# Respacing the feature rows over all 128 partitions, with a contiguous stationary-operand buffer and output stores split in three

A Trainium2 kernel in raw Bass, reviewed for correctness before it was run.

## The reference

~~~python
import numpy as np
import jax
import jax.numpy as jnp
def _softmax(x, axis=-1):
    return jax.nn.softmax(x, axis=axis)
def _gelu(x):
    return jax.nn.gelu(x, approximate=True)
def _silu(x):
    return jax.nn.silu(x)
def _sigmoid(x):
    return jax.nn.sigmoid(x)
def _layernorm(x, axis=-1, eps=1e-05):
    m = jnp.mean(x, axis=axis, keepdims=True)
    v = jnp.var(x, axis=axis, keepdims=True)
    return (x - m) / jnp.sqrt(v + eps)
def _scatter_add(tgt, idx, src, axis=0):
    return tgt.at[idx].add(src)
def _segment_sum(src, seg, n):
    return jax.ops.segment_sum(src, seg, n)
kernel_name = 'mk_rec_standalone_d1_rec_r8_f1486a'
def setup_inputs(seed: int=0):
    np.random.seed(seed)
    _w = jnp.asarray
    def _rec_inputs():
        import jax
        import jax.numpy as jnp
        _rk = jax.random.key(seed)
        r_feature = -0.0002422 + 0.999987 * jax.random.normal(jax.random.fold_in(_rk, 1), (2048, 200, 64), jnp.float32)
        return r_feature
    r_feature = _rec_inputs()
    def _L0_rec_setup():
        import jax, jax.numpy as jnp
        import numpy as np
        B, F, E = (256, 200, 64)
        key = jax.random.key(seed)
        k1, k2 = jax.random.split(key)
        feature = jax.random.normal(k1, (B, F, E), dtype=jnp.float32)
        weight = 0.01 * jax.random.normal(k2, (F, E, E), dtype=jnp.float32)
        return {'feature': feature, 'weight': weight}
    _L0_rec_all = _L0_rec_setup()
    _L0_rec_in = {k: v for k, v in _L0_rec_all.items() if k in ('weight',)}
    del _L0_rec_all
    return {'r_feature': r_feature, 'L0_rec_weight': _L0_rec_in['weight']}
def reference(r_feature, L0_rec_weight):
    import jax
    import jax.numpy as jnp
    def _L0_rec_ref(feature, weight):
        import jax, jax.numpy as jnp
        import numpy as np
        B, F, E = (256, 200, 64)
        bilinear = jnp.einsum('bie,ied->bid', feature, weight)
        out = jnp.einsum('bid,bjd->bij', bilinear, feature)
        return out
    y = _L0_rec_ref(r_feature, L0_rec_weight)
    return y
_drawn_inputs = setup_inputs
def setup_inputs(seed=0):
    import zlib
    import numpy as np
    out = dict(_drawn_inputs(seed))
    spreads = {}
    factors = {}
    for name, (base, spread) in spreads.items():
        noise = np.random.default_rng([zlib.crc32(name.encode()), seed]).standard_normal(out[name].shape)
        drawn = base * np.exp(spread * noise) if base else spread * noise
        out[name] = jnp.asarray(drawn.astype(out[name].dtype))
    for name, factor in factors.items():
        out[name] = (out[name] * factor).astype(out[name].dtype)
    return out
~~~

## The kernel before

This version passed the check below.

~~~python
from contextlib import ExitStack
import concourse.bass as bass
from concourse import mybir
from concourse.alu_op_type import AluOpType as ALU
F32 = mybir.dt.float32
def feature_interaction(nc, feature, weight, out):
    B, F, E = feature.shape
    NB = 128
    BLOCKS = B // NB
    FH = F // 2
    C = 4
    R = 4
    LINES = FH // C
    GROUPS = [8] * (FH // 8) + [FH % 8]
    NG = len(GROUPS)
    QUADS = NB // R
    PB = 2
    SETS_B = NB // PB
    XSLOTS = 4
    TILES = 3
    OSLOTS = 12
    WSLOTS = 4
    FA = FH // 16 * 16
    assert 2 * E == 128 and B % NB == 0 and FH % 8 == C and R == 2 * PB
    assert PB * F <= 512 and OSLOTS % 2 == 0
    feature_v = feature.rearrange("b f e -> b (f e)")
    weight_v = weight.rearrange("(m h) e d -> h e m d", h=2)
    out_v = out.rearrange("b (m h) j -> m b (h j)", h=2)
    transposed_at = {4 * u + 4 + 2 * (u // 6): u for u in range(1, NG)}
    weighed_at = {s + 2: u for s, u in transposed_at.items()}
    weighed_at[4] = 0
    transposed_at[SETS_B - 2] = NG
    assert all(s >= 2 * min(2 * u + 1, LINES - 1) + 1 for s, u in weighed_at.items())
    ctx = ExitStack()
    with ctx:
        def sbuf(name, shape):
            return ctx.enter_context(nc.sbuf_tensor(name, shape, F32))
        def sem(name):
            return ctx.enter_context(nc.semaphore(name))
        w = sbuf("w", [128, FH, E])
        ident = sbuf("ident", [128, 128])
        x = sbuf("x", [128, XSLOTS, 16 * E])
        xt = sbuf("xt", [128, QUADS, QUADS, C, R])
        bl = sbuf("bl", [128, NB, NB])
        win = sbuf("win", [128, WSLOTS, R, F + 1])
        staging = sbuf("staging", [FH, OSLOTS, PB, 2, F])
        ps = [ctx.enter_context(nc.psum_tensor(f"ps{q}", [128, 2, 512], F32)) for q in range(TILES)]
        made = ctx.enter_context(nc.psum_tensor("made", [128, 2, 512], F32))
        w_loaded = [sem(f"w_loaded{i}") for i in range(NG)]
        x_loaded = [sem(f"x_loaded{i}") for i in range(XSLOTS)]
        ident_zero = sem("ident_zero")
        ident_ready = sem("ident_ready")
        transposed = sem("transposed")
        xt_stored = sem("xt_stored")
        bilinear_done = sem("bilinear_done")
        bl_stored = sem("bl_stored")
        own_filled = sem("own_filled")
        win_filled = sem("win_filled")
        scores_done = sem("scores_done")
        staged_act = sem("staged_act")
        staged_dve = sem("staged_dve")
        out_written = [sem(f"out_written{i}") for i in range(OSLOTS)]
        rest_written = [sem(f"rest_written{i}") for i in range(OSLOTS // 2)]
        block = ctx.enter_context(nc.Block())
        def transpose_tile(n, u):
            tile = ps[0] if n == 0 and u % 2 else made
            cells = tile[:].rearrange("p l (k c r) -> p l k c r", c=C, r=R)
            return cells[:, 0:GROUPS[u] // C]
        def bilinear_tile(n, u):
            return ps[1 + u % 2] if n == 0 else made
        def line_of_xt(n, t):
            return xt[:, t, :, :, :] if n % 2 == 0 else xt[:, :, t, :, :]
        def group_of_xt(n, u):
            lines = slice(2 * u, 2 * u + GROUPS[u] // C)
            if n % 2 == 0:
                return xt[:, lines].rearrange("p l k c r -> p k l (c r)")
            return xt[:, :, lines].rearrange("p k l c r -> p k l (c r)")
        def quad_of_xt(n, k):
            return xt[:, 0:LINES, k, :, :] if n % 2 == 0 else xt[:, k, 0:LINES, :, :]
        def group_of_bl(n, u):
            if n % 2 == 0:
                return bl[:, 8 * u:8 * u + GROUPS[u], :]
            return bl[:, :, 8 * u:8 * u + GROUPS[u]]
        def rows_of_bl(n, b):
            return bl[:, 0:FH, b] if n % 2 == 0 else bl[:, b, 0:FH]
        def wait_staged(engine, s):
            if s % 2 == 0:
                engine.wait_ge(staged_act, s // 2 + 1)
            else:
                engine.wait_ge(staged_dve, s // 2 + 1)
        @block.sync
        def _(sp):
            def load_x(at):
                n, u = at // NG, at % NG
                if at >= XSLOTS:
                    sp.wait_ge(transposed, at - XSLOTS + 1)
                size = 2 * E * GROUPS[u]
                sp.dma_start(x[:, at % XSLOTS, 0:size],
                             feature_v[n * NB:(n + 1) * NB, 16 * E * u:16 * E * u + size]
                             ).then_inc(x_loaded[at % XSLOTS], 16)
            def load_w(u):
                ms = slice(8 * u, 8 * u + GROUPS[u])
                for h in range(2):
                    sp.dma_start(w[64 * h:64 * h + 64, ms, :], weight_v[h, :, ms, :]).then_inc(w_loaded[u], 16)
            def store(s):
                slot = s % OSLOTS
                wait_staged(sp, s)
                sp.dma_start(out_v[0:FA, PB * s:PB * (s + 1), :], staging[0:FA, slot]
                             ).then_inc(out_written[slot], 16)
            for u in range(NG + 1 + XSLOTS):
                if u < NG:
                    load_w(u)
                load_x(u)
            for n in range(BLOCKS):
                for s in range(SETS_B):
                    store(n * SETS_B + s)
                    if s in transposed_at:
                        at = (n + 1) * NG + transposed_at[s] + XSLOTS
                        if at < BLOCKS * NG:
                            load_x(at)
            for slot in range(OSLOTS):
                uses = (BLOCKS * SETS_B - slot + OSLOTS - 1) // OSLOTS
                sp.wait_ge(out_written[slot], 16 * uses)
                if slot % 2:
                    sp.wait_ge(rest_written[slot // 2], 16 * uses)
        @block.gpsimd
        def _(pool):
            nc.gpsimd.memset(ident[:], 0.0).then_inc(ident_zero, 1)
            pool.wait_ge(ident_zero, 1)
            nc.gpsimd.affine_select(out=ident[:], in_=ident[:], compare_op=ALU.not_equal, fill=1.0,
                                    base=0, pattern=[[-1, 128]], channel_multiplier=1
                                    ).then_inc(ident_ready, 1)
            def store_rest(s):
                slot = s % OSLOTS
                wait_staged(pool, s - 1)
                wait_staged(pool, s)
                nc.gpsimd.dma_start(out_v[FA:FH, PB * (s - 1):PB * (s + 1), :],
                                    staging[FA:FH, slot - 1:slot + 1].rearrange("p s b h j -> p (s b) (h j)")
                                    ).then_inc(rest_written[slot // 2], 16)
            for s in range(1, BLOCKS * SETS_B, 2):
                store_rest(s)
        @block.tensor
        def _(pe):
            def transposes(at):
                n, u = at // NG, at % NG
                pe.wait_ge(x_loaded[at % XSLOTS], 16 * (at // XSLOTS + 1))
                if n:
                    pe.wait_ge(xt_stored, at)
                    pe.wait_ge(bl_stored, at)
                elif u >= 2:
                    pe.wait_ge(xt_stored, u - 1)
                for c in range(GROUPS[u]):
                    last = nc.tensor.transpose(transpose_tile(n, u)[:, c // C, :, c % C, :],
                                               x[:, at % XSLOTS, 2 * E * c:2 * E * (c + 1)], ident[:])
                last.then_inc(transposed, 1)
            def bilinear(n, u):
                at = n * NG + u
                pe.wait_ge(xt_stored, at + 1)
                if n == 0:
                    pe.wait_ge(w_loaded[u], 32)
                    if u >= 2:
                        pe.wait_ge(bl_stored, u - 1)
                else:
                    pe.wait_ge(bl_stored, at)
                for c in range(GROUPS[u]):
                    m = 8 * u + c
                    for h in range(2):
                        last = nc.tensor.matmul(bilinear_tile(n, u)[64 * h:64 * h + 64, c // 4, NB * (c % 4):NB * (c % 4 + 1)],
                                                w[64 * h:64 * h + 64, m, :],
                                                line_of_xt(n, m // C)[64 * h:64 * h + 64, :, m % C, :],
                                                start=True, stop=True)
                last.then_inc(bilinear_done, 1)
            def scores(n, k, i):
                s = n * SETS_B + 2 * k + i
                if k == 0 and i == 0:
                    pe.wait_ge(bl_stored, (n + 1) * NG)
                if i == 0:
                    pe.wait_ge(win_filled, n * QUADS + k + 1)
                if s >= TILES:
                    wait_staged(pe, s - TILES)
                for b in range(PB):
                    for h in range(2):
                        last = nc.tensor.matmul(ps[s % TILES][0:FH, h, F * b:F * (b + 1)],
                                                rows_of_bl(n, R * k + PB * i + b)[64 * h:64 * h + 64],
                                                win[64 * h:64 * h + 64, (n * QUADS + k) % WSLOTS, PB * i + b,
                                                    1 - h:1 - h + F],
                                                start=True, stop=True)
                last.then_inc(scores_done, 1)
            pe.wait_ge(ident_ready, 1)
            transposes(0)
            transposes(1)
            for u in range(NG):
                bilinear(0, u)
                if u + 2 < NG:
                    transposes(u + 2)
            transposes(NG)
            for n in range(BLOCKS):
                for s in range(SETS_B):
                    scores(n, s // 2, s % 2)
                    if s in transposed_at and (n + 1) * NG + transposed_at[s] < BLOCKS * NG:
                        transposes((n + 1) * NG + transposed_at[s])
                    if s in weighed_at and n + 1 < BLOCKS:
                        bilinear(n + 1, weighed_at[s])
        def stage(engine, copy, staged, s):
            slot = s % OSLOTS
            engine.wait_ge(scores_done, s + 1)
            used = s // OSLOTS
            if used:
                engine.wait_ge(out_written[slot], 16 * used)
                engine.wait_ge(rest_written[slot // 2], 16 * used)
            copy(staging[:, slot, :, :, :].rearrange("p b h j -> p h b j"),
                 ps[s % TILES][0:FH, :, 0:PB * F].rearrange("p h (b j) -> p h b j", j=F)
                 ).then_inc(staged, 1)
        @block.scalar
        def _(act):
            def store_xt(at):
                n, u = at // NG, at % NG
                act.wait_ge(transposed, at + 1)
                lines = GROUPS[u] // C
                if n:
                    act.wait_ge(bilinear_done, n * NG)
                    act.wait_ge(own_filled, (n - 1) * QUADS + 2 * u + lines)
                nc.scalar.copy(group_of_xt(n, u), transpose_tile(n, u).rearrange("p l k c r -> p k l (c r)")
                               ).then_inc(xt_stored, 1)
            def store_bl(n, u):
                act.wait_ge(bilinear_done, n * NG + u + 1)
                if n:
                    act.wait_ge(scores_done, (n - 1) * SETS_B + 4 * u + GROUPS[u] // 2)
                cells = "p (c b) -> p c b" if n % 2 == 0 else "p (c b) -> p b c"
                rows = bilinear_tile(n, u)[:].rearrange("p a c -> p (a c)")[:, 0:NB * GROUPS[u]]
                nc.scalar.copy(group_of_bl(n, u), rows.rearrange(cells, b=NB)).then_inc(bl_stored, 1)
            store_xt(0)
            store_xt(1)
            for u in range(NG):
                store_bl(0, u)
                if u + 2 < NG:
                    store_xt(u + 2)
            store_xt(NG)
            for n in range(BLOCKS):
                for s in range(SETS_B):
                    if s % 2 == 0:
                        stage(act, nc.scalar.copy, staged_act, n * SETS_B + s)
                    if s in transposed_at and (n + 1) * NG + transposed_at[s] < BLOCKS * NG:
                        store_xt((n + 1) * NG + transposed_at[s])
                    if s in weighed_at and n + 1 < BLOCKS:
                        store_bl(n + 1, weighed_at[s])
        @block.vector
        def _(dve):
            def fill_own(q):
                n, k = q // QUADS, q % QUADS
                if k == 0:
                    dve.wait_ge(xt_stored, (n + 1) * NG)
                if q >= WSLOTS:
                    dve.wait_ge(scores_done, 2 * (q - WSLOTS) + 2)
                nc.vector.tensor_copy(win[:, q % WSLOTS, :, 1:F + 1:2].rearrange("p r (g c) -> p r g c", c=C),
                                      quad_of_xt(n, k).rearrange("p g c r -> p r g c")
                                      ).then_inc(own_filled, 1)
            def fill_other(q):
                dve.wait_ge(own_filled, q + 1)
                slot = q % WSLOTS
                nc.vector.tensor_copy(win[64:128, slot, :, 0:F:2], win[0:64, slot, :, 1:F + 1:2])
                nc.vector.tensor_copy(win[0:64, slot, :, 2:F + 1:2], win[64:128, slot, :, 1:F + 1:2]
                                      ).then_inc(win_filled, 1)
            LAST = BLOCKS * QUADS
            for q in range(WSLOTS - 1):
                fill_own(q)
                if q:
                    fill_other(q - 1)
            for q in range(LAST):
                if q + WSLOTS - 1 < LAST:
                    fill_own(q + WSLOTS - 1)
                if q + WSLOTS - 2 < LAST:
                    fill_other(q + WSLOTS - 2)
                stage(dve, nc.vector.tensor_copy, staged_dve, 2 * q + 1)
def kernel(r_feature, L0_rec_weight):
    import numpy as np
    import concourse.bacc as bacc
    from concourse.bass_utils import run_bass_kernel_spmd
    nc = bacc.Bacc("TRN2", target_bir_lowering=False, num_devices=1, dynamic_dma_scratch_size=2048)
    feature = np.ascontiguousarray(r_feature)
    weight = np.ascontiguousarray(L0_rec_weight)
    B, F, _ = feature.shape
    feature_dram = nc.dram_tensor("feature_dram", feature.shape, F32, kind="ExternalInput").ap()
    weight_dram = nc.dram_tensor("weight_dram", weight.shape, F32, kind="ExternalInput").ap()
    out_dram = nc.dram_tensor("out_dram", (B, F, F), F32, kind="ExternalOutput").ap()
    feature_interaction(nc, feature_dram, weight_dram, out_dram)
    done = run_bass_kernel_spmd(nc, [{"feature_dram": feature, "weight_dram": weight}], core_ids=[0])
    return done.results[0]["out_dram"]
~~~

## The change

The change spreads the 100 feature rows of each score tile over all 128 PSUM and staging partitions: features 0–63 on even partitions, 64–95 on 1 mod 4, the rest on 3 mod 4. The even and odd stores then draw on partitions from the whole range. `bl` uses the same numbering for features and batches, so the alternating in-place layout still works. In even blocks ScalarE copies each quad of batches into a small `rows` ring, which gives the score matmuls a contiguous 128-column stationary operand. Output goes out as an even store per set plus one odd store and one rest store per pair, each with its own semaphores, and the staging ring shrinks to ten slots to make room.

~~~diff
--- before.py
+++ after.py
@@ -17,13 +17,15 @@
     PB = 2
     SETS_B = NB // PB
     XSLOTS = 4
     TILES = 3
-    OSLOTS = 12
+    OSLOTS = 10
     WSLOTS = 4
-    FA = FH // 16 * 16
+    RSLOTS = 3
+    EVENS = 64
+    FA = 96
     assert 2 * E == 128 and B % NB == 0 and FH % 8 == C and R == 2 * PB
-    assert PB * F <= 512 and OSLOTS % 2 == 0
+    assert PB * F <= 512 and OSLOTS % 2 == 0 and FA < FH <= NB
     feature_v = feature.rearrange("b f e -> b (f e)")
     weight_v = weight.rearrange("(m h) e d -> h e m d", h=2)
     out_v = out.rearrange("b (m h) j -> m b (h j)", h=2)
     transposed_at = {4 * u + 4 + 2 * (u // 6): u for u in range(1, NG)}
@@ -42,9 +44,10 @@
         x = sbuf("x", [128, XSLOTS, 16 * E])
         xt = sbuf("xt", [128, QUADS, QUADS, C, R])
         bl = sbuf("bl", [128, NB, NB])
         win = sbuf("win", [128, WSLOTS, R, F + 1])
-        staging = sbuf("staging", [FH, OSLOTS, PB, 2, F])
+        rows = sbuf("rows", [128, RSLOTS, R, NB])
+        staging = sbuf("staging", [NB, OSLOTS, PB, 2, F])
         ps = [ctx.enter_context(nc.psum_tensor(f"ps{q}", [128, 2, 512], F32)) for q in range(TILES)]
         made = ctx.enter_context(nc.psum_tensor("made", [128, 2, 512], F32))
         w_loaded = [sem(f"w_loaded{i}") for i in range(NG)]
         x_loaded = [sem(f"x_loaded{i}") for i in range(XSLOTS)]
@@ -53,14 +56,17 @@
         transposed = sem("transposed")
         xt_stored = sem("xt_stored")
         bilinear_done = sem("bilinear_done")
         bl_stored = sem("bl_stored")
+        bl_cleared = sem("bl_cleared")
+        rows_filled = sem("rows_filled")
         own_filled = sem("own_filled")
         win_filled = sem("win_filled")
         scores_done = sem("scores_done")
         staged_act = sem("staged_act")
         staged_dve = sem("staged_dve")
-        out_written = [sem(f"out_written{i}") for i in range(OSLOTS)]
+        evens_written = [sem(f"evens_written{i}") for i in range(OSLOTS)]
+        odds_written = [sem(f"odds_written{i}") for i in range(OSLOTS // 2)]
         rest_written = [sem(f"rest_written{i}") for i in range(OSLOTS // 2)]
         block = ctx.enter_context(nc.Block())
         def transpose_tile(n, u):
             tile = ps[0] if n == 0 and u % 2 else made
@@ -76,14 +82,26 @@
                 return xt[:, lines].rearrange("p l k c r -> p k l (c r)")
             return xt[:, :, lines].rearrange("p k l c r -> p k l (c r)")
         def quad_of_xt(n, k):
             return xt[:, 0:LINES, k, :, :] if n % 2 == 0 else xt[:, k, 0:LINES, :, :]
+        def places(number, count=1):
+            if number < EVENS:
+                return slice(2 * number, 2 * (number + count) - 1, 2)
+            if number < FA:
+                return slice(4 * (number - EVENS) + 1, 4 * (number + count - EVENS) - 2, 4)
+            return slice(4 * (number - FA) + 3, 4 * (number + count - FA), 4)
         def group_of_bl(n, u):
+            at = places(8 * u, GROUPS[u])
             if n % 2 == 0:
-                return bl[:, 8 * u:8 * u + GROUPS[u], :]
-            return bl[:, :, 8 * u:8 * u + GROUPS[u]]
-        def rows_of_bl(n, b):
-            return bl[:, 0:FH, b] if n % 2 == 0 else bl[:, b, 0:FH]
+                return bl[:, at, 0:NB:2], bl[:, at, 1:NB:2].rearrange("p c (g j) -> p c j g", j=2)
+            return bl[:, 0:NB:2, at], bl[:, 1:NB:2, at].rearrange("p (g j) c -> p j g c", j=2)
+        def quad_of_bl(n, k):
+            assert n % 2 == 0
+            return bl[:, :, places(R * k, R)].rearrange("p m r -> p r m")
+        def row_of_bl(n, b):
+            if n % 2:
+                return bl[:, places(b).start, :]
+            return rows[:, (n // 2 * QUADS + b // R) % RSLOTS, b % R, :]
         def wait_staged(engine, s):
             if s % 2 == 0:
                 engine.wait_ge(staged_act, s // 2 + 1)
             else:
@@ -104,10 +122,15 @@
                     sp.dma_start(w[64 * h:64 * h + 64, ms, :], weight_v[h, :, ms, :]).then_inc(w_loaded[u], 16)
             def store(s):
                 slot = s % OSLOTS
                 wait_staged(sp, s)
-                sp.dma_start(out_v[0:FA, PB * s:PB * (s + 1), :], staging[0:FA, slot]
-                             ).then_inc(out_written[slot], 16)
+                sp.dma_start(out_v[0:EVENS, PB * s:PB * (s + 1), :], staging[places(0, EVENS), slot]
+                             ).then_inc(evens_written[slot], 16)
+                if s % 2:
+                    wait_staged(sp, s - 1)
+                    sp.dma_start(out_v[EVENS:FA, PB * (s - 1):PB * (s + 1), :],
+                                 staging[places(EVENS, FA - EVENS), slot - 1:slot + 1].rearrange("p s b h j -> p (s b) (h j)")
+                                 ).then_inc(odds_written[slot // 2], 16)
             for u in range(NG + 1 + XSLOTS):
                 if u < NG:
                     load_w(u)
                 load_x(u)
@@ -119,24 +142,26 @@
                         if at < BLOCKS * NG:
                             load_x(at)
             for slot in range(OSLOTS):
                 uses = (BLOCKS * SETS_B - slot + OSLOTS - 1) // OSLOTS
-                sp.wait_ge(out_written[slot], 16 * uses)
+                sp.wait_ge(evens_written[slot], 16 * uses)
                 if slot % 2:
+                    sp.wait_ge(odds_written[slot // 2], 16 * uses)
                     sp.wait_ge(rest_written[slot // 2], 16 * uses)
         @block.gpsimd
         def _(pool):
             nc.gpsimd.memset(ident[:], 0.0).then_inc(ident_zero, 1)
             pool.wait_ge(ident_zero, 1)
             nc.gpsimd.affine_select(out=ident[:], in_=ident[:], compare_op=ALU.not_equal, fill=1.0,
                                     base=0, pattern=[[-1, 128]], channel_multiplier=1
                                     ).then_inc(ident_ready, 1)
+            nc.gpsimd.memset(bl[:, places(FH, NB - FH), :], 0.0).then_inc(bl_cleared, 1)
             def store_rest(s):
                 slot = s % OSLOTS
                 wait_staged(pool, s - 1)
                 wait_staged(pool, s)
                 nc.gpsimd.dma_start(out_v[FA:FH, PB * (s - 1):PB * (s + 1), :],
-                                    staging[FA:FH, slot - 1:slot + 1].rearrange("p s b h j -> p (s b) (h j)")
+                                    staging[places(FA, FH - FA), slot - 1:slot + 1].rearrange("p s b h j -> p (s b) (h j)")
                                     ).then_inc(rest_written[slot // 2], 16)
             for s in range(1, BLOCKS * SETS_B, 2):
                 store_rest(s)
         @block.tensor
@@ -175,14 +200,16 @@
                 if k == 0 and i == 0:
                     pe.wait_ge(bl_stored, (n + 1) * NG)
                 if i == 0:
                     pe.wait_ge(win_filled, n * QUADS + k + 1)
+                    if n % 2 == 0:
+                        pe.wait_ge(rows_filled, n // 2 * QUADS + k + 1)
                 if s >= TILES:
                     wait_staged(pe, s - TILES)
                 for b in range(PB):
                     for h in range(2):
-                        last = nc.tensor.matmul(ps[s % TILES][0:FH, h, F * b:F * (b + 1)],
-                                                rows_of_bl(n, R * k + PB * i + b)[64 * h:64 * h + 64],
+                        last = nc.tensor.matmul(ps[s % TILES][:, h, F * b:F * (b + 1)],
+                                                row_of_bl(n, R * k + PB * i + b)[64 * h:64 * h + 64],
                                                 win[64 * h:64 * h + 64, (n * QUADS + k) % WSLOTS, PB * i + b,
                                                     1 - h:1 - h + F],
                                                 start=True, stop=True)
                 last.then_inc(scores_done, 1)
@@ -205,12 +232,13 @@
             slot = s % OSLOTS
             engine.wait_ge(scores_done, s + 1)
             used = s // OSLOTS
             if used:
-                engine.wait_ge(out_written[slot], 16 * used)
+                engine.wait_ge(evens_written[slot], 16 * used)
+                engine.wait_ge(odds_written[slot // 2], 16 * used)
                 engine.wait_ge(rest_written[slot // 2], 16 * used)
             copy(staging[:, slot, :, :, :].rearrange("p b h j -> p h b j"),
-                 ps[s % TILES][0:FH, :, 0:PB * F].rearrange("p h (b j) -> p h b j", j=F)
+                 ps[s % TILES][:, :, 0:PB * F].rearrange("p h (b j) -> p h b j", j=F)
                  ).then_inc(staged, 1)
         @block.scalar
         def _(act):
             def store_xt(at):
@@ -225,22 +253,42 @@
             def store_bl(n, u):
                 act.wait_ge(bilinear_done, n * NG + u + 1)
                 if n:
                     act.wait_ge(scores_done, (n - 1) * SETS_B + 4 * u + GROUPS[u] // 2)
-                cells = "p (c b) -> p c b" if n % 2 == 0 else "p (c b) -> p b c"
-                rows = bilinear_tile(n, u)[:].rearrange("p a c -> p (a c)")[:, 0:NB * GROUPS[u]]
-                nc.scalar.copy(group_of_bl(n, u), rows.rearrange(cells, b=NB)).then_inc(bl_stored, 1)
+                weighed = bilinear_tile(n, u)[:].rearrange("p a c -> p (a c)")[:, 0:NB * GROUPS[u]]
+                weighed = weighed.rearrange("p (c b) -> p c b", b=NB)
+                low, high = group_of_bl(n, u)
+                order = ("p c b -> p c b", "p c (j g) -> p c j g") if n % 2 == 0 else ("p c b -> p b c", "p c (j g) -> p j g c")
+                nc.scalar.copy(low, weighed[:, :, 0:EVENS].rearrange(order[0]))
+                nc.scalar.copy(high, weighed[:, :, EVENS:NB].rearrange(order[1], j=2)).then_inc(bl_stored, 1)
+            def fill_rows(n, k):
+                q = n // 2 * QUADS + k
+                if k == 0:
+                    act.wait_ge(bl_stored, (n + 1) * NG)
+                    if n == 0:
+                        act.wait_ge(bl_cleared, 1)
+                if q >= RSLOTS:
+                    before = q - RSLOTS
+                    act.wait_ge(scores_done, 2 * (before // QUADS * 2 * QUADS + before % QUADS) + 2)
+                nc.scalar.copy(rows[:, q % RSLOTS], quad_of_bl(n, k)).then_inc(rows_filled, 1)
             store_xt(0)
             store_xt(1)
             for u in range(NG):
                 store_bl(0, u)
                 if u + 2 < NG:
                     store_xt(u + 2)
             store_xt(NG)
+            for k in range(RSLOTS - 1):
+                fill_rows(0, k)
             for n in range(BLOCKS):
                 for s in range(SETS_B):
                     if s % 2 == 0:
                         stage(act, nc.scalar.copy, staged_act, n * SETS_B + s)
+                        k = s // 2 + RSLOTS - 1
+                        if n % 2 == 0 and k < QUADS:
+                            fill_rows(n, k)
+                        elif n % 2 and n + 1 < BLOCKS and k >= QUADS:
+                            fill_rows(n + 1, k - QUADS)
                     if s in transposed_at and (n + 1) * NG + transposed_at[s] < BLOCKS * NG:
                         store_xt((n + 1) * NG + transposed_at[s])
                     if s in weighed_at and n + 1 < BLOCKS:
                         store_bl(n + 1, weighed_at[s])
~~~

## The check

The check is the build for the chip, then a run in the instruction-level simulator with its race detector on. The run must end, and the outputs must be finite and agree with the reference within bounds. The ways it can end:

A. it passes
B. a data race: two accesses to the same memory (SBUF, PSUM or DRAM) that nothing orders, a PSUM bank conflict among them
C. a semaphore race: a wait that different increments can meet, or an increment or clear that is not ordered with a wait and can change what the wait sees
D. deadlock or hang: instructions wait on each other for ever, whether the build finds the cycle, the simulator stops, or the run times out
E. NaN or inf turns up in an output or on the way
F. wrong values: finite, but they differ from the reference by more than the check allows
G. a read of memory that was never written or still holds another tile's data, or an access out of bounds
H. the build refuses the kernel: no space, an operand or instruction that the hardware rules do not allow, or a check of the builder such as low-precision accumulation
I. the chip stops the program with an error

## The review, before the run

**Numbering.** `places` gives 0,2..126 for 0–63, 1,5..125 for 64–95 and 3,7..127 for 96–127. The slice lengths equal `count` in all three branches. Groups of 8 and quads of 4 never cross 64 or 96, and `places(96, 4)` is 3,7,11,15.

In `group_of_bl`, odd position 1+2(2g+j) is 1+4g+2j. Hence j=0 is batch 64+g and j=1 is batch 96+g, which matches `"p c (j g) -> p c j g"` on `weighed[:, :, EVENS:NB]`. The odd-block form matches too. The three stores read exactly the partitions of features 0–63, 64–95 and 96–99, so values look right.

**Uninitialised reads.** Score matmuls now read 128 columns, 28 of which belong to no feature. `nc.gpsimd.memset(bl[:, places(FH, NB - FH), :], 0.0)` clears rows 19,23..127. The other 100 rows are fully written by block 0, so `bl` is finite everywhere.

Later blocks find old finite data in those places. It reaches only PSUM and staging partitions that are never stored.

**Memset ordering.** ScalarE waits `bl_cleared` in `fill_rows(0, 0)`, before its first read of those rows and before `store_bl(1, u)` overwrites them. PE reads them in block 1, ordered through `rows_filled` and `bl_stored`. `store_bl(0, u)` may run beside the memset but touches other rows.

**`bl` reuse.** Feature group u occupies the same places as batches 8u..8u+7. `store_bl` waits for `scores_done` at `4 * u + GROUPS[u] // 2` sets of the previous block. In odd blocks this covers the direct PE reads, stale columns included. In even blocks it covers the ScalarE read, since PE waited on `rows_filled` first. The `low` copy has no increment; the `high` copy behind it on the same engine has one, as `fill_other` already does on VectorE.

**`rows` ring.** The reuse wait for q≥3 comes to n·64+2k+2 for the even block and quad of q−3, which is correct across blocks: q=32 waits for 60. PE waits `n // 2 * QUADS + k + 1`. Even blocks fill 0 and 1 ahead, then 2..31 at s=0..58; odd blocks fill the next two at s=60 and 62.

**Deadlock.** `fill_rows(n + 1, 0)` at s=60 needs all 13 groups of the next block. The last `weighed_at` entry is s=58, earlier on the same engine. Within a block the reuse wait is already met by the preceding `stage`. ScalarE at step s waits for PE at step s or before, while PE needs fills from four steps earlier and `staged` from three earlier. No cycle appears.

**Staging.** 1024 sets over ten slots. `stage` waits 16·used on evens, odds and rest before overwriting. Pairs share `slot // 2` because ten is even. Each semaphore has one DMA in flight, since the next store of that slot needs the restage that waited on it. Final counts are 103 for slots 0–3 and 102 after; both members of a pair agree.

**PSUM.** Each matmul writes 128 partitions × 200 columns, h picks the bank, and `stage` reads only columns 0–399. The old M=100 already touched all four quadrants, so bank ordering is unchanged.

**Space and operands.** Per partition: 25600+512+16384+65536+65536+12864+6144+32000 = 224576 bytes, below the previous 224832. ScalarE patterns have at most three free dimensions, as before. No compute operand steps partitions.

**Least trust.** The DMA sources step partitions by 2 or 4, as in `staging[places(0, EVENS), slot]`. The Trainium skill, "DMA: Bandwidth & Descriptors", warns about partition steps in non-leading dimensions; here the step is in dim 0 and the later dimensions stay inside the row. A builder restriction on it is the main residual risk.

Chances: A 86%, B 4%, C 1%, D 2%, E 1%, F 2%, G 1%, H 3%, I 0%.
Forecast: A

## The result

The version passed the check. It also gave the right result on a Trainium2 chip.

## Why

The version passed the check and gave the right result on a chip. No variant with a part left out is shown, so every broken form below is not run and follows from the code.

**Numbering.** A feature's partition, the place from which a batch is read in `bl` and the stores' source partitions come from `places`. Batches are written through the slices `0:NB:2` and `1:NB:2` in `group_of_bl`, which have to agree with it. Feature 64 lands on partition 1, and the odd store reads `staging[places(EVENS, FA - EVENS), slot - 1:slot + 1]`, which starts at 1 with step 4.

The odd positions interleave two ranges: 1+4g is batch 64+g and 3+4g is batch 96+g. The destination therefore splits as `(g j)` and the source as `(j g)`. Splitting the source as `(g j)` too would put batch 64+2g at place 1+4g. The shapes would still match, and only the values would be wrong (not run).

**Places without a feature.** Score matmuls use a 128-wide stationary operand although there are only 100 feature rows, each standing for a pair of the 200 features. In block 0, `fill_rows` reads all 128 rows of `bl`, and no `store_bl(0, u)` writes rows 19, 23 to 127.

The memset of `bl[:, places(FH, NB - FH), :]` supplies them, and `act.wait_ge(bl_cleared, 1)` orders it before the first read. Without the memset and its wait, ScalarE would read memory never written. Without the wait, Pool and ScalarE would race (both not run). Later blocks leave finite old values there, and their products reach only PSUM and staging partitions that no store reads.

**`bl` in place.** Feature group u of the next block covers the places of batches 8u to 8u+7, or 96 to 99 for the last group. `store_bl` waits for `scores_done` at 4u+4 sets of the block before, or 4u+2 for the last group.

In an even block ScalarE reads those places through `fill_rows`; the wait covers this because PE waited on `rows_filled` first. Only the `high` copy increments `bl_stored`. The `low` copy precedes it on the same engine, whose queue is first in, first out.

**The `rows` ring and the engine order.** The reuse wait maps ring index back to even blocks: q=32 waits for 60, the end of quad 29 of block 0.

The look-ahead matters more. `fill_rows(n + 1, 0)` waits for all 13 groups of block n+1. The last of them, `store_bl(n + 1, 12)`, sits at s=58 on the same engine, since `transposed_at` puts u=12 at 56 and `weighed_at` adds 2. With `RSLOTS = 3`, that fill sits at s=60, after it.

With four slots the fill would move to s=58. In code order it precedes the `store_bl` call of that step, so ScalarE would wait on an increment that only its own later instruction makes (not run). With the look-ahead tied to `RSLOTS - 1` and this code order, three is the largest ring that avoids this.

**Staging.** Ten slots are even, so a pair never wraps, and `slot // 2` names the same pair in the stores and in `stage`. Both stagers wait 16·used on evens, odds and rest. Leaving out the new odds wait would let a copy overwrite staging while the pair's odd store still reads it (not run). The ending waits match: 103 uses for slots 0 to 3 and 102 for the others.

**Space.** Tensors take 224576 bytes per partition against 224832 before, so dropping two staging slots pays for `rows`.

The evidence does not show whether the respacing made the kernel faster, since no timings are given.

## On a chip

The simulator pass left open whether DMAs with partition steps of 2 and 4 address silicon as written, and whether real timing hits a PSUM collision, which the page "PSUM — Partial Sum Buffer" of the Trainium skill says raises an error and mostly gives colliding readers wrong data. The chip run is reported to have given the right result, which settles the addressing for these shapes. That unlucky timings cannot collide rests on the waits in the code.

## The review in hindsight

The forecast was right. The deciding steps were the row-by-row account of the memset ("ScalarE waits `bl_cleared` in `fill_rows(0, 0)`, before its first read of those rows") and the placing of the look-ahead fill at s=60 after the last `weighed_at` entry at s=58. Those two closed the uninitialised read and the self-wait, two places where this change could have failed.

The review put the least trust in the DMA sources with a partition step, and correctly noted that the step stays in dim 0; the build accepted them. It did not say how narrow the ring's margin is: a fourth `rows` slot would put the fill ahead of `store_bl(n + 1, 12)` in the same step. That does not affect the forecast, but it is the fact a later editor of `RSLOTS` needs.

## What to carry to other kernels

When an operand is widened past the data it carries, list the rows that no producer writes, then find the line that fills them and the wait that orders it before the first read. When a copy is placed ahead in an engine's own program, locate both the copy and the last instruction it waits for by step number and by code order within the step, because a deeper ring can move the waiter ahead of its own producer. When a layout is renumbered, carry sample indices through every writer, reader and store, since a swapped split can keep the shapes legal.
